# A change to a kernel

A Trainium2 kernel in raw Bass. Each change is traced through the code before it is run; then its result is given, and at the end why.

## The inputs

The reference program's inputs, by name, type and shape:

~~~text
L0_attn_x: float32 [1, 2048, 128]
L0_attn_Wq: float32 [16, 128]
L0_attn_bq: float32 [16]
L0_attn_Wk: float32 [16, 128]
L0_attn_bk: float32 [16]
L0_attn_Wv: float32 [128, 128]
L0_attn_bv: float32 [128]
L0_attn_gamma: float32 [1]
L0_ffn_gate_w: float32 [128, 64]
L0_ffn_gate_bias: float32 [64]
L0_ffn_all_gate_proj: float32 [64, 128, 96]
L0_ffn_all_up_proj: float32 [64, 128, 96]
L0_ffn_all_down_proj: float32 [64, 96, 128]
L0_ffn_sh_gate: float32 [128, 192]
L0_ffn_sh_up: float32 [128, 192]
L0_ffn_sh_down: float32 [192, 128]
L1_attn_W_off: float32 [128, 64]
L1_attn_b_off: float32 [64]
L1_attn_W_attn: float32 [128, 32]
L1_attn_b_attn: float32 [32]
L1_attn_W_out: float32 [128, 128]
L1_attn_b_out: float32 [128]
L1_ffn_gate_w: float32 [8, 128]
L1_ffn_gate_up_proj: float32 [8, 1024, 128]
L1_ffn_down_proj: float32 [8, 128, 512]
~~~

## The kernel

This version passes the check below. Parts that the changes do not touch are left out, as marked.

~~~python
import math
from contextlib import ExitStack
import concourse.bass as bass
import numpy as np
from concourse import mybir
P = 128
T = 2048
NT = T // P
BANK = 512
CH = 512
NC = T // CH
H = 8
DQK, DV = 2, 16
G = 2
HG = H // G
KROWS = 9 * DQK
KSC = KROWS + 3
EPS = 1e-5
E0, TOP0, SCALE0 = 64, 6, 2.5
E1, TOP1 = 8, 2
HP, PT = 32, 4
H0, SH = 96, 192
TILES0 = (T * TOP0 + E0 * (P - 1)) // P
PAIRS0 = (TILES0 + 1) // 2
BLOCKS0 = E0 * T // P
NXP = 6
NYP = 4
I1 = 512
ROUND = 1.5 * 2.0 ** 23
XW = P + 1 + E1
# ... lines 31 to 36 stand in the diff
PF_COLS = [("vx", P), ("vy", P), ("rows", 2 * P)]
PB_COLS = [("ud", 2 * P), ("selq", 2 * P), ("selk", 4 * P)]
def columns(cols):
    at, out = 0, {}
    for name, n in cols:
        out[name] = (at, at + n)
        at += n
    return out, at
FC, NF = columns(F32_COLS)
BC, NB = columns(BF_COLS)
PFC, NPF = columns(PF_COLS)
PBC, NPB = columns(PB_COLS)
DIRS = 32
PARTS = 3 * 2 * H * DQK
HIGH_PARTS, MIDDLE_PARTS = (1, 2, 4, 6), (3, 5, 7, 8)
def constants():
    c = {}
    p = np.arange(P)
    c["ident"] = c["identb"] = np.eye(P)
# ... lines 56 to 89 left out
    selw, sela, selb = np.zeros((P, 2, P)), np.zeros((P, 2, P)), np.zeros((P, 4, P))
    for m in range(2):
        selw[64 + 16 * m + p // 8, m, p] = 1
# ... lines 93 to 95 left out
    c["selw"], c["sela"], c["selb"] = selw.reshape(P, -1), sela.reshape(P, -1), selb.reshape(P, -1)
# ... lines 97 to 108 left out
def build(nc, a, out):
# ... lines 110 to 118 left out
    with ctx:
        def sb(name, shape, dt=f32, stack=ctx):
            return stack.enter_context(nc.sbuf_tensor(name, shape, dt))
        sems = {}
        def sem(name):
            if name not in sems:
                sems[name] = ctx.enter_context(nc.semaphore(name))
            return sems[name]
        CF = sb("CF", [P, NF])
        CB = sb("CB", [P, NB], bf16)
        X = sb("X", [P, NT, P])
# ... lines 130 to 157 left out
        slot0 = sb("slot0", [P, NT, TOP0], i32)
        slotc = sb("slotc", [P, NT, TOP0], i32)
        og = sb("og", [P, 16])
        wtok = sb("wtok", [P, NT, TOP0])
        PS = ctx.enter_context(nc.psum_tensor("PS", [P, 8 * BANK], f32))
        def cf(name, lo=0, hi=None):
            s, e = FC[name]
            return CF[:, s + lo:(s + hi if hi else e)]
# ... lines 166 to 174 left out
        def bank(b, n=1):
            return PS[:, b * BANK:(b + n) * BANK]
# ... lines 177 to 225 left out
        GB = sb("GB", [P, NT, TOP0, P], f32, home)
        home.close()
        low = ExitStack()
        sb("unused1", [P, 27488], f32, low)
        W1D = sb("W1D", [P, E1, I1 // P, P], f32, low)
        W1GU = sb("W1GU", [P, E1, 2 * I1], f32, low)
        low.close()
        lk = ExitStack()
        sb("unused2", [P, E0 * 2 * H0], f32, lk)
        OL = sb("OL", [P, 4, 2 * HP], f32, lk)
        TS = sb("TS", [P, NT, 3 * HP], f32, lk)
        ix = [sb(f"ix{i}", [P, 4, HP], f32, lk) for i in range(4)]
        lmax = sb("lmax", [P, 4, 8], f32, lk)
        TI = sb("TI", [2 * HP, T], bf16, lk)
        TW = sb("TW", [3 * HP, T], f32, lk)
        OH = [sb(f"OH{i}", [P, CH], f32, lk) for i in range(4)]
        WE = [sb(f"WE{i}", [P, CH], f32, lk) for i in range(2)]
        AW = [sb(f"AW{i}", [P, CH], f32, lk) for i in range(2)]
        PR = [sb(f"PR{i}", [P, CH], f32, lk) for i in range(2)]
# ... lines 245 to 251 stand in the diff
        key1 = sb("key1", [P, 4, E1], f32, lk)
        mask1 = sb("mask1", [P, 4, E1], f32, lk)
        MB = sb("MB", [P, NT, E1], bf16, lk)
        top1 = sb("top1", [P, 4, 8], f32, lk)
        rmax1 = sb("rmax1", [P, 4], f32, lk)
        root_off = sb("root_off", [P, 4], f32, lk)
        passed = sb("passed", [P, E1, NT], f32, lk)
        prod = sb("prod", [P, E1, E1], f32, lk)
        ntile = sb("ntile", [P, E1], f32, lk)
        upto = sb("upto", [P, E1], f32, lk)
        over = sb("over", [P, TILES1, 1 + E1], f32, lk)
        onehot = sb("onehot", [P, TILES1, E1], f32, lk)
        below1 = sb("below1", [1, TILES1, E1], f32, lk)
        tilef = sb("tilef", [1, 3, TILES1], f32, lk)
        tiles1 = sb("tiles1", [1, 2, TILES1], i32, lk)
        slot = sb("slot", [P, NT, TOP1], i32, lk)
        lk.close()
# ... lines 269 to 284 left out
        IN_FLIGHT = 3
# ... lines 286 to 301 left out
            c, g, half = ROUNDS[rnd]
            return rnd, c, g, half, n, hp
        def place_of(u):
            return u - ROUND_START[UNITS[u][0]]
        ACT_RELUS = (14, 25, 27, 31)
        LATE_RELUS = (18, 21, 25)
        def routing_place(u):
            rnd, c, g, half, n, hp = pair_of(u)
            if c >= 1 and half is None and g == 0:
                return place_of(u)
            return u - ROUND_START[HALVES] if half == 0 else -1
        def late_place(u):
            return u - ROUND_START[HALVES + 2] if pair_of(u)[3] == 1 else -1
        def sums_at(rnd):
            c, g, half = ROUNDS[rnd]
            return (6 + rnd % 2) * BANK if half is None else 6 * BANK + g * HALF
        def relu_on_act(u):
# ... lines 319 to 324 stand in the diff
            at = (2 * row + side) * P + i
            return nc.values_load_multi_w_load_instructions(
                table[0:1, at:at + n], engines=(engine,), min_val=0, max_val=top,
                skip_runtime_bounds_check_because="DVE bounds every number of the table to the blocks and experts there are")[1]
        @block.sync
        def _(sp):
            def load(dst, src, name="loaded"):
                sp.dma_start(dst, src).then_inc(sem(name), 16)
            def rows_in(q):
                load(X[:, 4 * q:4 * q + 4, :], a["x"][q * CH:(q + 1) * CH, :].rearrange("(t p) c -> p t c", p=P), f"rows_in{q}")
            rows_in(0)
            rows_in(2)
            load(CF[:, 0:P], a["consts"][:, 0:P], "qkv_loaded")
            load(wqk[:, :], a["wqk"], "qkv_loaded")
            load(bqk[:, :], a["bqk"], "qkv_loaded")
            load(wvt[:, :], a["wvt"], "qkv_loaded")
            load(bvb[:, :], a["bv"].partition_broadcast(P), "qkv_loaded")
# ... lines 342 to 396 left out
            sp.wait_ge(sem("scattered0"), 16 * NT * TOP0)
# ... lines 398 to 430 left out
        def _(pe):
            mm = nc.tensor.matmul
            ident = cf("ident")
            def turned(q):
                pe.wait_ge(sem("xn_ready"), q + 1)
                for t in range(4 * q, 4 * q + 4):
                    last = nc.tensor.transpose(PS[:, t * P:(t + 1) * P], XN[:, t, 0:P], ident)
# ... lines 438 to 446 left out
            def extents(c):
# ... lines 448 to 452 left out
                for g in range(G):
                    last = mm(bank(2 * (c % 2) + g), cp("ud", g)[0:PARTS, :], SPL[0:PARTS, c * CH:(c + 1) * CH], start=True, stop=True)
                last.then_inc(sem("extent_psum"), 1)
            def spread(n):
# ... lines 457 to 464 left out
                mm(bank(4 + n % 4), lhs, rhs, start=True, stop=True).then_inc(sem("spread"), 1)
# ... lines 466 to 506 left out
            for c in range(NC):
                mm(bank(4 + c), cb("identb"), QS[1][:, c * CH:(c + 1) * CH], start=True, stop=False, skip_group_check=True)
            pe.wait_ge(sem("bound_ready"), 4)
            for c in range(2, NC):
                mm(bank(c), cb("identb"), QS[0][:, c * CH:(c + 1) * CH], start=True, stop=False, skip_group_check=True)
            pe.wait_ge(sem("single_ready"), MR_READY)
            for g in range(G):
                for t in range(NT):
                    last = mm(PS[:, 4 * g * BANK + t * P:4 * g * BANK + (t + 1) * P], MR[:, g, t, :], cb("identb"),
                              start=(g == 0 and t < NT // 2), stop=True, skip_group_check=True)
                last.then_inc(sem("mrows_psum"), 1)
            def heads_of(u):
                rnd, c, g, half, n, hp = pair_of(u)
                for h in ((hp,) if half is None else range(2)):
                    for k in range(2):
                        r = slice(64 * k, 64 * k + 64)
                        o = bank(2 * (u % 3) + k)
# ... lines 524 to 528 left out
            def scores(u):
# ... lines 530 to 532 left out
                for o, keys, r, x, first in heads_of(u):
                    last = mm(o, keys, QS[g][r, x], start=first, stop=True, skip_group_check=not first)
                last.then_inc(sem("scores_done"), 1)
            def shifted(u):
# ... lines 537 to 541 left out
                for o, keys, r, x, first in heads_of(u):
                    last = mm(o, keys, QM[g][r, x], start=False, stop=True, skip_group_check=True)
                last.then_inc(sem("logits_done"), 1)
            def values(u):
# ... lines 546 to 553 left out
                for j in range(HG):
                    last = mm(PS[32 * j:32 * j + 32, at:at + HALF], VS[:, n, g * HG + j, :],
                              PB[u // 2 % 3][:, 2 * (j % 2) + j // 2, q], start=(n == 0 and hp == 0), stop=(n == NT - 1),
                              skip_group_check=True)
                last.then_inc(sem("values_done"), 1)
            def sums_turned(p, b):
# ... lines 560 to 565 left out
                for tt in range(2):
                    for g in range(G):
                        x = slice((2 * (p % 2) + tt) * P, (2 * (p % 2) + tt + 1) * P)
                        last = nc.tensor.transpose(PS[:, b * BANK + (2 * tt + g) * P:b * BANK + (2 * tt + g + 1) * P],
                                                   OT[g][:, x], ident)
                last.then_inc(sem("o_psum"), 1)
            def rows_turned(s, b):
# ... lines 573 to 575 left out
                for i in range(n):
                    last = nc.tensor.transpose(PS[:, b * BANK + i * P:b * BANK + (i + 1) * P], XN[:, t0 + i, 0:P], ident)
# ... lines 578 to 585 left out
            def counts0(s, b):
# ... lines 587 to 590 left out
                mm(o, cb("before"), chosen[:, t0:t0 + n, :].rearrange("p t e -> p (t e)"), start=True, stop=False,
                   skip_group_check=True)
                for i in range(n - 1):
                    mm(o[:, (i + 1) * E0:].rearrange("p (t e) -> p t e", e=E0), cb("onesb"),
                       chosen[:, t0 + i, :].unsqueeze(1).to_broadcast([P, n - 1 - i, E0]), start=False, stop=False,
                       skip_group_check=True)
                last = mm(o.rearrange("p (t e) -> p t e", e=E0), cb("onesb"), earlier[:, :].unsqueeze(1).to_broadcast([P, n, E0]),
                          start=False, stop=True, skip_group_check=True)
# ... lines 599 to 641 left out
            for t in range(2):
                mm(totals, cb("onesb"), chosen[:, NT - 2 + t, :], start=(t == 0), stop=False, skip_group_check=True)
            mm(totals, cb("onesb"), earlier[:, :], start=False, stop=True, skip_group_check=True).then_inc(sem("single_psum"), 1)
            pe.wait_ge(sem("single_ready"), TABLE_COLS)
            for k in range(2):
                for h in range(2):
                    last = mm(PS[0:1, 2 * BANK + (2 * k + h) * P:2 * BANK + (2 * k + h + 1) * P], tcol[:, k, h:h + 1], ident,
                              start=True, stop=True)
            last.then_inc(sem("table_psum"), 1)
            def pair_turned(i):
# ... lines 652 to 654 left out
                for k in range(2):
                    last = nc.tensor.transpose(PS[:, (i % 2) * BANK + k * P:(i % 2) * BANK + (k + 1) * P], XP[i % NXP][:, k, :], ident)
# ... lines 657 to 689 left out
                    pair_turned(i + 3)
                pair_down(i)
            def shared(q):
                x = slice(q * CH, (q + 1) * CH)
                for i in range(2):
                    u = 2 * q + i
                    if u >= 2:
                        pe.wait_ge(sem("shared_hidden"), u - 1)
                    for k, b, name in ((0, i, "shared_gate"), (1, 2 + i, "shared_up")):
                        mm(bank(b)[0:H0, :], wshg[:, k * SH + i * H0:k * SH + (i + 1) * H0], XT[:, x], start=True,
                           stop=True).then_inc(sem(name), 1)
            def shared_down(q):
                pe.wait_ge(sem("shared_hidden"), 2 * q + 2)
                if q >= 2:
                    pe.wait_ge(sem("shared_added"), q - 1)
                for t in range(4):
                    o = bank(4 + q % 2)[:, t * P:(t + 1) * P]
# ... lines 707 to 715 stand in the diff
            def chunk_turned(n, name, q, b):
                pe.wait_ge(sem(name), q + 1)
                if n >= 2:
                    pe.wait_ge(sem("rows_out"), n - 1)
                for i in range(4):
                    last = nc.tensor.transpose(PS[:, b * BANK + i * P:b * BANK + (i + 1) * P], XN[:, 4 * q + i, 0:P], ident)
                last.then_inc(sem("rows_turned"), 1)
            def offsets(q):
                pe.wait_ge(sem("rows_out"), TURN_OF_LOOKUP[q] + 1)
                if q >= 1:
                    pe.wait_ge(sem("ol_taken"), q)
                    pe.wait_ge(sem("filled_act"), 2 * q)
                for i in range(4):
                    last = mm(PS[:, BANK + i * 64:BANK + (i + 1) * 64], XT[:, (4 * q + i) * P:(4 * q + i + 1) * P], wol[:, :],
                              start=True, stop=True)
                last.then_inc(sem("ol_psum"), 1)
            def router1(q):
# ... lines 733 to 738 left out
            def counts1(q):
# ... lines 740 to 742 left out
                for t in range(4 * q):
                    mm(o, cb("onesb"), MB[:, t, :].unsqueeze(1).to_broadcast([P, 4, E1]), start=(t == 0), stop=False,
                       skip_group_check=True)
                pe.wait_ge(sem("chosen1"), q + 1)
                mm(o, cb("before"), MB[:, 4 * q:4 * q + 4, :], start=(q == 0), stop=False, skip_group_check=True)
                for i in range(3):
                    last = mm(o[:, i + 1:4, :], cb("onesb"), MB[:, 4 * q + i, :].unsqueeze(1).to_broadcast([P, 3 - i, E1]),
                              start=False, stop=(i == 2), skip_group_check=True)
                last.then_inc(sem("counts1_psum"), 1)
                if q == NC - 1:
                    for t in range(NT):
                        last = mm(totals1, cb("onesb"), MB[:, t, :], start=(t == 0), stop=(t == NT - 1), skip_group_check=True)
                    last.then_inc(sem("single_psum"), 1)
            def tables():
                pe.wait_ge(sem("single_ready"), DX_READY)
                mm(PS[:, 7 * BANK:7 * BANK + P], cf("ones"), wout[:, :], start=True, stop=True)
                mm(PS[:, 7 * BANK + P:7 * BANK + P + 8], cf("selx"), dx[:, :], start=True, stop=True).then_inc(sem("single_psum"), 1)
            def weights_turned(q):
                pe.wait_ge(sem("ts_ready"), q + 1)
                if q >= 1:
                    pe.wait_ge(sem("rows_out"), TURN_OF_ROUTER[q - 1] + 1)
                for i in range(4):
                    last = nc.tensor.transpose(PS[0:96, 2 * BANK + i * P:2 * BANK + (i + 1) * P], TS[:, 4 * q + i, :], ident)
                last.then_inc(sem("ts_psum"), 1)
            FILLS = [("b", 0), ("b", 1), ("b", 2), ("w", 0), ("b", 3), ("w", 1), ("a", 0), ("r", 0), ("a", 1), ("r", 1)]
            def fills(q):
                x = slice(q * CH, (q + 1) * CH)
                pe.wait_ge(sem("ti_ready"), 2 * q + 1)
                for kind, i in FILLS:
                    if q == NC - 1 and (kind, i) == ("r", 0):
# ... lines 773 to 781 stand in the diff
                        if i == 3:
                            pe.wait_ge(sem("filled_dve"), 9 * q + 1)
                        last = mm(bank(3 + i % 3), cb("selb")[0:32, i * P:(i + 1) * P], TI[0:32, x], start=True, stop=True)
                    elif kind == "a":
                        pe.wait_ge(sem("filled_dve"), 9 * q + 2 + i)
                        last = mm(bank(4 + i), cb("sela")[32:64, i * P:(i + 1) * P], TI[32:64, x], start=True, stop=True)
# ... lines 788 to 793 stand in the diff
                    last.then_inc(sem("fill_psum"), 1)
            def lookup(q):
                if q >= 1:
                    pe.wait_ge(sem("counts1_out"), q)
                pe.wait_ge(sem("filled_dve"), 9 * q + 9)
                for i in range(4):
                    o = PS[:, 7 * BANK + i:7 * BANK + i + 1]
                    last = mm(o, PR[0][:, i * P:(i + 1) * P], cf("ones", 0, 1), start=True, stop=True, skip_group_check=True)
                last.then_inc(sem("lookup_psum"), 1)
            for q in range(NC - 1):
                if q >= 1:
                    chunk_turned(TURN_OF_ROUTER[q - 1], "xn3_ready", q - 1, 2)
                chunk_turned(TURN_OF_LOOKUP[q], "xn2_ready", q, 0)
# ... lines 807 to 819 stand in the diff
            router1(NC - 2)
            pe.wait_ge(sem("filled_act"), 2 * NC - 2)
            spare_products(8)
            weights_turned(NC - 1)
            fills(NC - 1)
            lookup(NC - 1)
            pe.wait_ge(sem("filled_act"), 2 * NC)
            spare_products(10)
            chunk_turned(TURN_OF_ROUTER[NC - 1], "xn3_ready", NC - 1, 2)
            router1(NC - 1)
            counts1(NC - 1)
            def slots_turned(j):
                pe.wait_ge(sem(f"xg_loaded{j % NXG}"), 16 * (j // NXG + 1))
                if j >= 2:
                    pe.wait_ge(sem("turned_out"), j - 1)
                nc.tensor.transpose(PS[:, (j % 2) * BANK:(j % 2) * BANK + P], XG[j % NXG][:, 0:P], ident).then_inc(sem("turned"), 1)
            def gate_up(j):
                pe.wait_ge(sem("turned_out"), j + 1)
# ... lines 838 to 870 left out
        def _(act):
            A = nc.scalar.activation
# ... lines 873 to 877 left out
            def norm_out(q):
                act.wait_ge(sem("xt_psum"), q + 1)
                nc.scalar.copy(XT[:, q * CH:(q + 1) * CH], bank(q)).then_inc(sem("xt_ready"), 1)
            def high_part(c):
                x = slice(c * CH, (c + 1) * CH)
                act.wait_ge(sem("f_ready"), c + 1)
                nc.scalar.copy(TB[0][:, x], F[:, x]).then_inc(sem("part_ready"), 1)
            def middle_part(c):
                x = slice(c * CH, (c + 1) * CH)
                act.wait_ge(sem("rest1_ready"), c + 1)
                nc.scalar.copy(TB[1][:, x], F[:, x]).then_inc(sem("part_ready"), 1)
            def norm0_act(q):
                act.wait_ge(sem("xn_ready"), q)
                act.wait_ge(sem("norm_terms"), SHIFT_AT[q])
                for t in range(4 * q, 4 * q + 4):
                    last = A(XN[:, t, 0:P], X[:, t, :], ACT.Identity, bias=shift[:, t:t + 1], scale=rstd[:, t:t + 1])
                last.then_inc(sem("xn_ready"), 1)
            def values_out(c):
# ... lines 896 to 898 left out
                nc.scalar.copy(VS[:, 4 * c:4 * c + 4, :, 0:DV], bank(c).rearrange("p (t h d) -> p t h d", h=H, d=DV)).then_inc(
# ... lines 900 to 918 left out
            for n in range(24):
# ... lines 920 to 924 left out
                nc.scalar.copy(o[:, c * CH:(c + 1) * CH], bank(4 + n % 4)).then_inc(sem("copied"), 1)
            act.wait_ge(sem("mrows_psum"), 1)
            nc.scalar.copy(QM[0][:, T // 2:], bank(2, 2)).then_inc(sem("copied"), 1)
            act.wait_ge(sem("mrows_psum"), 2)
            nc.scalar.copy(QM[1][:, 0:T // 2], bank(4, 2)).then_inc(sem("copied"), 1)
            nc.scalar.copy(QM[1][:, T // 2:], bank(6, 2)).then_inc(sem("copied"), 1)
            def sums_out(rnd):
# ... lines 932 to 936 left out
                nc.scalar.copy(OT[g][:, x], PS[:, sums_at(rnd):sums_at(rnd) + x.stop - x.start]).then_inc(sem("sums_taken"), 1)
            def rows_out(s, b):
                t0, n = SUBS[s]
                act.wait_ge(sem("xt_psum"), NC + s + 1)
                nc.scalar.copy(XT[:, t0 * P:(t0 + n) * P], bank(b)[:, 0:n * P]).then_inc(sem("xt_ready"), 1)
            def gates0_out(s, b):
                act.wait_ge(sem("gates0_psum"), s + 1)
                A(sc[:, tiles_of(s), :], PS[:, b * BANK:b * BANK + SUBS[s][1] * E0].rearrange("p (t e) -> p t e", e=E0), ACT.Exp,
                  scale=-1.0).then_inc(sem("gates0_out"), 1)
            for u in range(N_PAIRS):
                rnd, c, g, half, n, hp = pair_of(u)
                r = place_of(u)
                if u + 1 < N_PAIRS and relu_on_act(u + 1):
                    act.wait_ge(sem("scores_done"), u + 2)
                    A(pair_banks(u + 1), pair_banks(u + 1), ACT.Relu, scale=4.0).then_inc(sem("act_relu_done"), 1)
# ... lines 952 to 954 left out
                if half is None:
                    A(PB[u // 2 % 3][:, 2 * hp:2 * hp + 2, :], pair_banks(u).rearrange("p (j q) -> p j q", j=2),
                      ACT.Exp).then_inc(sem("exp_done"), 1)
                else:
                    A(PB[u // 2 % 3][:, :, (u % 2) * HALF:(u % 2 + 1) * HALF].rearrange("p (h k) q -> p k h q", h=2),
# ... lines 960 to 973 left out
            def pair_out(i):
# ... lines 975 to 977 left out
                nc.scalar.copy(YP[i % NYP][:, :, :], PS[:, (6 + i % 2) * BANK:(6 + i % 2) * BANK + 2 * P].rearrange(
# ... lines 979 to 983 left out
                    blocks = numbers(mybir.EngineType.Activation, 1, 1, i, 4, BLOCKS0)
                if i >= NXP:
                    act.wait_ge(sem("pair_turned"), i - NXP + 1)
                act.dma_start(XP[i % NXP][:, 1, :], slots0_dram[ds(blocks[i % 4], 1)].squeeze(0)).then_inc(
                    sem(f"xp_loaded{i % NXP}"), 16)
            act.wait_ge(sem("table_ready"), 1)
            act.wait_ge(sem("scattered0"), 16 * NT * TOP0)
            for i in range(NXP):
                odd_in(i)
            for i in range(PAIRS0):
                act.wait_ge(sem("pair_gates"), i + 1)
                if i >= 2:
                    act.wait_ge(sem("pair_hidden"), i - 1)
                A(SP2[i % 2][:, 0:2 * P], PS[0:H0, (2 + i % 2) * BANK:(2 + i % 2) * BANK + 2 * P], ACT.Silu).then_inc(
                    sem("pair_silu"), 1)
                if i + NXP < PAIRS0:
                    odd_in(i + NXP)
# ... lines 1001 to 1007 stand in the diff
                A(SHS[u % 2], bank(u % 2)[0:H0, :], ACT.Silu).then_inc(sem("shared_silu"), 1)
            def chunk_out(n, q, b):
                act.wait_ge(sem("rows_turned"), n + 1)
                nc.scalar.copy(XT[:, q * CH:(q + 1) * CH], bank(b)).then_inc(sem("rows_out"), 1)
            table_turn = iter(range(1, 12))
            def table_ahead(function):
                A(epsc[:, next(table_turn):][:, :1], epsc[:, 0:1], function)
            def deviation(name, q):
                t = slice(4 * q, 4 * q + 4)
                act.wait_ge(sem(name), q + 1)
                A(rstd[:, t], moments[:, t, 1], ACT.Sqrt, bias=epsc[:, 0:1]).then_inc(sem("deviations"), 1)
            def router1_exp(q):
                t = slice(4 * q, 4 * q + 4)
                act.wait_ge(sem("router1_ready"), q + 1)
                A(pr1[:, t, :], pr1[:, t, :], ACT.Exp).then_inc(sem("scores1_ready"), 1)
            def lookup_exp(q):
                t = slice(4 * q, 4 * q + 4)
                act.wait_ge(sem("logits_ready"), q + 1)
                A(TS[:, t, 64:96], TS[:, t, 64:96], ACT.Exp).then_inc(sem("exps_ready"), 1)
            def lookup_out(q):
                x = slice(q * CH, (q + 1) * CH)
                act.wait_ge(sem("ts_psum"), q + 1)
                nc.scalar.copy(TI[:, x], PS[0:64, 2 * BANK:3 * BANK]).then_inc(sem("ti_ready"), 1)
                nc.scalar.copy(TW[64:96, x], PS[64:96, 2 * BANK:3 * BANK]).then_inc(sem("ti_ready"), 1)
                for m in range(2):
# ... lines 1033 to 1039 stand in the diff
                    deviation("moments3", q - 1)
                deviation("moments2", q)
                table_ahead(ACT.Exp)
                if q >= 1:
                    chunk_out(TURN_OF_ROUTER[q - 1], q - 1, 2)
                chunk_out(TURN_OF_LOOKUP[q], q, 0)
# ... lines 1046 to 1052 stand in the diff
            table_ahead(ACT.Exp)
            chunk_out(TURN_OF_LOOKUP[NC - 1], NC - 1, 0)
            chunk_out(TURN_OF_ROUTER[NC - 2], NC - 2, 2)
            lookup_exp(NC - 1)
            router1_exp(NC - 2)
            lookup_out(NC - 1)
            table_ahead(ACT.Sqrt)
            deviation("moments3", NC - 1)
            table_ahead(ACT.Exp)
            chunk_out(TURN_OF_ROUTER[NC - 1], NC - 1, 2)
            router1_exp(NC - 1)
            def weights_placed(j):
                expert = act.value_load(tiles1[0:1, 0, j:j + 1], min_val=0, max_val=E1 - 1)
                if j >= 2:
                    act.wait_ge(sem("up_done"), j - 1)
                nc.scalar.copy(WB[j % 2][:, :], W1GU[:, ds(expert, 1), :].squeeze(1)).then_inc(sem("w_placed"), 1)
            act.wait_ge(sem("w1_loaded"), 32 * E1)
            act.wait_ge(sem("experts_known"), 1)
            weights_placed(0)
            weights_placed(1)
            for j in range(TILES1):
# ... lines 1074 to 1076 left out
                A(SG[j % 2][:, :], bank(2 + 2 * (j % 2)), ACT.Silu).then_inc(sem("gate_silu"), 1)
# ... lines 1078 to 1080 left out
        def _(pool):
# ... lines 1082 to 1145 left out
            def chunk_scatter(s, first, last, pace):
# ... lines 1147 to 1149 left out
                for n in range(first, last):
                    t, k = SUBS[s][0] + n // TOP0, n % TOP0
# ... lines 1152 to 1162 left out
            for s in range(NC - 1):
# ... lines 1164 to 1168 left out
                if s < NC - 2:
                    chunk_scatter(s, 0, 4 * TOP0, 4)
# ... lines 1171 to 1181 left out
            chunk_scatter(3, 8, 2 * TOP0, None)
            chunk_scatter(4, 0, 2 * TOP0, None)
# ... lines 1184 to 1200 left out
            def gathers(q, first, last):
                for n in range(first, last):
                    t, k = 4 * q + n // TOP0, n % TOP0
                    g = TOP0 * t + k
                    if g >= IN_FLIGHT:
                        pool.wait_ge(sem(f"gathered{g % IN_FLIGHT}"), 16 * (g // IN_FLIGHT))
                    gp.indirect_dma_start(GB[:, t, k, :], None, y0_dram.rearrange("b p d -> (b p) d"),
                                          bass.IndirectOffsetOnAxis(ap=slotc[:, t, k:k + 1], axis=0)).then_inc(
                                              sem(f"gathered{g % IN_FLIGHT}"), 16)
# ... lines 1210 to 1217 left out
            gathers(0, 0, 4 * TOP0)
            for q in range(1, NC):
                gathers(q, 0, TOP0)
                gathers(q, TOP0, 4 * TOP0)
# ... lines 1222 to 1236 left out
        def _(dve):
            v = nc.vector
            TS_, TT, STT = v.tensor_scalar, v.tensor_tensor, v.scalar_tensor_tensor
# ... lines 1240 to 1245 left out
            def step(ins):
                dve.wait_ge(sem("dve_step"), marked(ins))
# ... lines 1248 to 1272 left out
            v.tensor_copy(padrow[:, P:P + 1].bitcast(i32), cf("tok", NT, NT + 1)).then_inc(sem("pad_ready"), 1)
# ... lines 1274 to 1278 left out
            def rest(c):
                x = slice(c * CH, (c + 1) * CH)
                dve.wait_ge(sem("part_ready"), HIGH_PARTS[c])
                STT(F[:, x], TB[0][:, x], cf("psel")[0:PARTS, 0:1], F[:, x], ALU.mult, ALU.add).then_inc(sem("rest1_ready"), 1)
            def split(c):
                x = slice(c * CH, (c + 1) * CH)
                dve.wait_ge(sem("part_ready"), MIDDLE_PARTS[c])
                STT(SPL[0:PARTS, x], TB[1][:, x], cf("psel")[0:PARTS, 1:2], F[:, x], ALU.mult, ALU.add).then_inc(
# ... lines 1287 to 1299 left out
            for c in range(NC):
                dve.wait_ge(sem("extent_psum"), c + 1)
                v.reduce_max(ext[:, :, c], bank(2 * (c % 2), 2).rearrange("p (g k) -> p g k", g=G), AX.X).then_inc(
# ... lines 1303 to 1307 left out
            v.tensor_copy(XN[:, :, P:P + 1].bitcast(i32), cf("tok", 0, NT).unsqueeze(2)).then_inc(sem("rows_ready"), 1)
            dve.wait_ge(sem("single_psum"), CORNERS_PSUM)
            step(v.tensor_copy(vtb[:, :], PS[:, 0:G * P]))
            step(STT(vtx[:, :], vtb[:, :], cf("ksel")[:, 0:1], PS[:, 0:G * P], ALU.mult, ALU.add))
            step(v.tensor_copy(vtb[:, :], vtx[:, :]))
            STT(VV[:, :], vtb[:, :], cf("ksel")[:, 1:2], vtx[:, :], ALU.mult, ALU.add).then_inc(sem("single_ready"), 1)
            bound, above, rest = (small[:, i, :] for i in range(3))
            for i in range(4):
                dve.wait_ge(sem("bound_psum"), i + 1)
                v.reduce_max(bound[:, i * 32:(i + 1) * 32],
                             bank(2 * (i % 2), 2).rearrange("p (a b) -> p a b", b=DIRS), AX.X).then_inc(sem("bound_ready"), 1)
            dve.wait_ge(sem("bound_ready"), 4)
            step(STT(above, bound, 5.0, bound, ALU.mult, ALU.max))
# ... lines 1321 to 1328 left out
            TT(QM[0][:, 0:T // 2], bank(0, 2), QS[0][:, 0:T // 2], ALU.add).then_inc(sem("single_ready"), 1)
            def sums_scaled(p, b):
# ... lines 1331 to 1333 left out
                o = bank(b).rearrange("p (a b) -> p a b", b=32)
                step(v.reciprocal(og[:, :], o[:, :, DV]))
                STT(TQ[:, (p % 2) * 2 * P:(p % 2 + 1) * 2 * P].rearrange("p (a b) -> p a b", b=DV), o[:, :, 0:DV], gam[:, 0:1],
# ... lines 1337 to 1350 left out
            def chunk_choose(s):
# ... lines 1352 to 1356 left out
                step(v.memset(top8[:, 0:n, TOP0:8], -3e38))
# ... lines 1358 to 1361 left out
            def chunk_slots(s, b):
# ... lines 1363 to 1365 left out
                TT(keyed[:, t, :], PS[:, b * BANK:b * BANK + n * E0].rearrange("p (t e) -> p t e", e=E0),
                   cf("base0").unsqueeze(1).to_broadcast([P, n, E0]), ALU.add).then_inc(sem("counts0_out"), 1)
# ... lines 1368 to 1372 left out
                TS_(slot0[:, t, :], tops[:, t, 0:TOP0], -1.0, None, ALU.add).then_inc(sem("slots0_ready"), 1)
# ... lines 1374 to 1425 left out
            def tiles_counted():
# ... lines 1427 to 1429 left out
                step(TT(passed0[:, :, :], PS[:, 0:E0].unsqueeze(2).to_broadcast([P, E0, NT]),
                        cf("k16").unsqueeze(1).to_broadcast([P, E0, NT]), ALU.is_gt))
# ... lines 1432 to 1435 left out
            def table_columns():
                jno = cf("jno")
# ... lines 1438 to 1444 left out
                step(STT(tcol[:, 1, :], tcol[:, 2, :], float(T // P), tcol[:, 4, :], ALU.mult, ALU.add))
                TS_(tcol[:, 1, :], tcol[:, 1, :], float(BLOCKS0), None, ALU.min).then_inc(sem("single_ready"), 1)
            def rows_found():
                step(STT(delta[:, :], scan[0][:, E0 - 1:2 * E0 - 1], float(P), cf("base0"), ALU.mult, ALU.subtract))
                step(STT(keyed[:, :, :], keyed[:, :, :], 1.0, delta[:, :].unsqueeze(1).to_broadcast([P, NT, E0]), ALU.add, ALU.add))
# ... lines 1450 to 1453 left out
                TS_(slotc[:, :, :], tops[:, :, 0:TOP0], -1.0, None, ALU.add).then_inc(sem("slotc_ready"), 1)
# ... lines 1455 to 1464 left out
            match = chosen[:, :, :].rearrange("p t e -> p (t e)").bitcast(f32)[:, 0:TOP0 * E0].rearrange("p (k e) -> p k e", e=E0)
            MATCHES = 3 * NT + 5
            match_mark = 0
            def weights_matched(n):
# ... lines 1469 to 1472 left out
                if n < 3 * NT:
                    if part == 0:
                        ins = TT(match, keyed[:, t, :].unsqueeze(1).to_broadcast([P, TOP0, E0]),
                                 tops[:, t, 0:TOP0].unsqueeze(2).to_broadcast([P, TOP0, E0]), ALU.is_equal)
                    elif part == 1:
                        ins = TT(match, match, sc[:, t, :].unsqueeze(1).to_broadcast([P, TOP0, E0]), ALU.mult)
                    else:
                        ins = v.reduce_sum(wtok[:, t, :], match, AX.X)
                elif n == 3 * NT:
                    ins = v.reduce_sum(rsum0[:, :], wtok[:, :, :], AX.X)
# ... lines 1483 to 1488 left out
                else:
                    ins = TT(wtok[:, :, :], wtok[:, :, :], rsum0[:, :].unsqueeze(2).to_broadcast([P, NT, TOP0]), ALU.mult)
# ... lines 1491 to 1500 left out
                if i + 3 < PAIRS0:
                    pair_turned_out(i + 3)
                if 2 <= i < 2 + MATCHES:
                    weights_matched(i - 2)
            dve.wait_ge(sem("dve_step"), match_mark)
            dve.wait_ge(sem("pair_down"), PAIRS0)
            def shared_hidden(q):
                for i in range(2):
                    u = 2 * q + i
                    dve.wait_ge(sem("shared_silu"), u + 1)
                    dve.wait_ge(sem("shared_up"), u + 1)
                    if u >= 2:
                        dve.wait_ge(sem("shared_down"), u // 2)
                    TT(SHH[i], bank(2 + i)[0:H0, :], SHS[i], ALU.mult).then_inc(sem("shared_hidden"), 1)
            def shared_added(q):
                dve.wait_ge(sem("shared_down"), q + 1)
                TT(X[:, 4 * q:4 * q + 4, :], X[:, 4 * q:4 * q + 4, :], bank(4 + q % 2).rearrange("p (t c) -> p t c", c=P),
# ... lines 1518 to 1527 stand in the diff
                    last = v.bn_aggr(moments[:, t, :], stats[:, t, :])
                last.then_inc(sem(name), 1)
            def scaled(n, q, name):
                t = slice(4 * q, 4 * q + 4)
                dve.wait_ge(sem("deviations"), n + 1)
                step(v.reciprocal(rstd[:, t], rstd[:, t]))
                step(STT(root_off[:, :], rstd[:, t], -0.5, rstd[:, t], ALU.mult, ALU.mult))
                step(STT(root_off[:, :], moments[:, t, 1], EPS, root_off[:, :], ALU.add, ALU.mult))
                step(STT(rstd[:, t], root_off[:, :], 1.5, rstd[:, t], ALU.add, ALU.mult))
                for t in range(4 * q, 4 * q + 4):
                    last = TS_(XN[:, t, 0:P], X[:, t, :], moments[:, t, 0:1], rstd[:, t:t + 1], ALU.subtract, ALU.mult)
                last.then_inc(sem(name), 1)
            def lookup_index(q):
                t = slice(4 * q, 4 * q + 4)
                if q == 0:
                    dve.wait_ge(sem("rows_out"), 1)
                    TS_(dx[:, :], cf("amask"), XT[:, 0:1], None, ALU.mult).then_inc(sem("single_ready"), 1)
# ... lines 1545 to 1553 left out
                step(STT(mag, off, -1.0, off, ALU.mult, ALU.max))
# ... lines 1555 to 1557 left out
                step(STT(adj, idx, ROUND, mag, ALU.subtract, ALU.is_gt))
                step(STT(mag, idx, ROUND, adj, ALU.subtract, ALU.subtract))
# ... lines 1560 to 1570 left out
                STT(TS[:, t, 0:32], TS[:, t, 32:64], -16.0, idx, ALU.mult, ALU.add).then_inc(sem("ts_ready"), 1)
            def lookup_tables():
                dve.wait_ge(sem("single_psum"), TABLES_PSUM)
                v.tensor_copy(cw[:, :], PS[:, 7 * BANK:7 * BANK + P])
                TT(BD[:, :].rearrange("p (h q) -> p h q", q=8), PS[:, 7 * BANK + P:7 * BANK + P + 8].unsqueeze(1).to_broadcast([P, 8, 8]),
                   cf("bdmask").rearrange("p (h q) -> p h q", q=8), ALU.mult).then_inc(sem("single_ready"), 1)
            def filled(q, between=None):
                t = slice(4 * q, 4 * q + 4)
                for d in range(4):
                    dve.wait_ge(sem("fill_psum"), 8 * q + d + 1)
                    TS_(OH[d][:, :], bank(3 + d % 3), cf("bval"), None, ALU.is_equal).then_inc(sem("filled_dve"), 1)
                for i in range(2):
                    dve.wait_ge(sem("fill_psum"), 8 * q + 5 + 2 * i)
                    dve.wait_ge(sem("filled_act"), 2 * q + i + 1)
                    STT(AW[i][:, :], bank(4 + i), cf("aval"), WE[i][:, :], ALU.is_equal, ALU.mult).then_inc(sem("filled_dve"), 1)
                    if i == 0 and between is not None:
                        between()
                TT(X[:, t, :], X[:, t, :], boutb[:, :].unsqueeze(1).to_broadcast([P, 4, P]), ALU.add).then_inc(sem("x_biased"), 1)
                for i in range(2):
                    dve.wait_ge(sem("fill_psum"), 8 * q + 6 + 2 * i)
                    dve.wait_ge(sem("filled_dve"), 9 * q + 5 + i)
                    TT(PR[i][:, :], bank(2 * i), AW[i][:, :], ALU.mult).then_inc(sem("filled_dve"), 1)
                dve.wait_ge(sem("filled_dve"), 9 * q + 8)
                TT(PR[0][:, :], PR[0][:, :], PR[1][:, :], ALU.add).then_inc(sem("filled_dve"), 1)
            def looked_up(q):
                t = slice(4 * q, 4 * q + 4)
                dve.wait_ge(sem("lookup_psum"), q + 1)
                dve.wait_ge(sem("x_biased"), q + 1)
                for i in range(4):
                    last = STT(X[:, 4 * q + i, :], cw[:, :], PS[:, 7 * BANK + i:7 * BANK + i + 1], X[:, 4 * q + i, :], ALU.mult, ALU.add)
                last.then_inc(sem("x_lookup"), 1)
                dve.wait_ge(sem("x_lookup"), q + 1)
                for i in range(4 * q, 4 * q + 4):
                    last = v.bn_stats(stats[:, i, :], X[:, i, :])
                step(last)
# ... lines 1606 to 1628 left out
            def router1_slots(q):
                t = slice(4 * q, 4 * q + 4)
                dve.wait_ge(sem("counts1_psum"), q + 1)
                TT(key1[:, :, :], PS[:, 7 * BANK + 64:7 * BANK + 64 + 4 * E1].rearrange("p (t e) -> p t e", e=E1),
                   cf("base0", 0, E1).unsqueeze(1).to_broadcast([P, 4, E1]), ALU.add).then_inc(sem("counts1_out"), 1)
# ... lines 1634 to 1643 left out
            for i in range(4):
                combined(0, i)
                if i < 2:
                    shared_hidden(2 + i)
                    shared_added(2 + i)
            moments_of(0, "moments2")
            step(v.memset(over[:, :, 0:1], 1.0))
            for q in range(NC - 1):
                if q >= 1:
                    scaled(TURN_OF_ROUTER[q - 1], q - 1, "xn3_ready")
                scaled(TURN_OF_LOOKUP[q], q, "xn2_ready")
                if q >= 1:
                    router1_logits(q - 1)
                combined(q + 1, 0)
                if q >= 1:
                    router1_chosen(q - 1)
                lookup_index(q)
                if q >= 1:
                    router1_slots(q - 1)
# ... lines 1663 to 1681 stand in the diff
            router1_logits(NC - 2)
            router1_chosen(NC - 2)
            filled(NC - 1, lambda: router1_slots(NC - 2))
            looked_up(NC - 1)
            moments_of(NC - 1, "moments3")
            scaled(TURN_OF_ROUTER[NC - 1], NC - 1, "xn3_ready")
            router1_logits(NC - 1)
            router1_chosen(NC - 1)
            router1_slots(NC - 1)
            dve.wait_ge(sem("single_psum"), TOTALS1)
            step(TT(passed[:, :, :], PS[:, 5 * BANK:5 * BANK + E1].unsqueeze(2).to_broadcast([P, E1, NT]),
                    cf("k16").unsqueeze(1).to_broadcast([P, E1, NT]), ALU.is_gt))
            step(v.reduce_sum(ntile[:, :], passed[:, :, :], AX.X))
            step(TT(prod[:, :, :], ntile[:, :].unsqueeze(1).to_broadcast([P, E1, E1]),
                    cf("tri").rearrange("p (a b) -> p a b", b=E1), ALU.mult))
            step(v.reduce_sum(upto[:, :], prod[:, :, :], AX.X))
            tileno = cf("tileno")
# ... lines 1699 to 1704 left out
            step(STT(tilef[:, 2, :], tilef[:, 0, :], float(NT), tilef[:, 1, :], ALU.mult, ALU.add))
# ... lines 1706 to 1722 left out
            for j in range(TILES1):
# ... lines 1724 to 1729 left out
                TT(HT[j % 2][:, :], bank(3 + 2 * (j % 2)), SG[j % 2][:, :], ALU.mult).then_inc(sem("hidden_done"), 1)
# ... lines 1731 to 1744 left out
def _layout(i):
# ... lines 1746 to 1749 left out
    for part in range(3):
        for n, w, b, scale in ((0, "L0_attn_Wk", "L0_attn_bk", 1.0), (1, "L0_attn_Wq", "L0_attn_bq", 0.2 / math.sqrt(DQK))):
            r = slice((2 * part + n) * H * DQK, (2 * part + n + 1) * H * DQK)
            wqk[:, r], bqk[r, 0], bqk[r, 1] = f[w].T, f[b], scale
# ... lines 1754 to 1780 left out
~~~

## The check

Each version is built for the chip and then run in the instruction-level simulator with its race detector on. The run must end, and the outputs must be finite and agree with the reference within bounds. A version can fail by a data race, a semaphore race, a deadlock, NaN or inf, wrong values, a read of memory that it has not written, or a refusal by the build. The simulator fills memory that was never written with NaN and refuses most reads of bytes that still belong to an earlier tile.

## Change 1, to the kernel above

~~~diff
--- before.py
+++ after.py
@@ -31,6 +31,7 @@
 TILES1 = (T * TOP1 + E1 * (P - 1)) // P
 BLOCKS1 = E1 * T // P
 NXG = 7
+NDG = 3
 F32_COLS = [("ident", P), ("ksel", 2), ("psel", 2), ("bval", 1), ("aval", 1), ("selx", P), ("amask", 8),
             ("bdmask", 64), ("ones", P), ("selw", 2 * P), ("k16", NT), ("tri", E1 * E1), ("tileno", TILES1), ("tok", NT + 1), ("base0", E0), ("jno", 2)]
 BF_COLS = [("identb", P), ("selb", 4 * P), ("sela", 2 * P), ("before", P), ("onesb", P)]
@@ -245,7 +246,7 @@
         SHS, SHH = ([OH[2 * k + i][0:H0, :] for i in range(2)] for k in range(2))
         dx = sb("dx", [P, 8], f32, lk)
         BD = sb("BD", [P, P // 2], f32, lk)
-        routed = sb("routed", [P, P], f32, lk)
+        DG = sb("DG", [P, NDG, TOP0, P], f32, lk)
         cw = sb("cw", [P, P], f32, lk)
         pr1 = sb("pr1", [P, NT, E1], f32, lk)
         pm1 = sb("pm1", [P, 4, E1], f32, lk)
@@ -319,6 +320,8 @@
             return routing_place(u) in ACT_RELUS or late_place(u) in LATE_RELUS
         def relus(u, on_act):
             return sum(relu_on_act(w) == on_act for w in range(u + 1))
+        def routed_sums():
+            return PS[:, 6 * BANK:6 * BANK + P]
         def pair_banks(u):
             return bank(2 * (u % 3), 2)
         def numbers(engine, row, side, i, n, top):
@@ -707,9 +710,22 @@
                     for i in range(2):
                         last = mm(o, SHH[i][:, t * P:(t + 1) * P], wshd[:, i, :], start=(i == 0), stop=(i == 1))
                 last.then_inc(sem("shared_down"), 1)
+            def routed(t):
+                pe.wait_ge(sem("weights_spread"), t + 1)
+                if t >= 1:
+                    pe.wait_ge(sem("routed_added"), t)
+                for k in range(TOP0):
+                    g = TOP0 * t + k
+                    pe.wait_ge(sem(f"gathered{g % IN_FLIGHT}"), 16 * (g // IN_FLIGHT + 1))
+                    last = mm(routed_sums(), DG[:, t % NDG, k, :], GB[:, t, k, :], start=(k == 0), stop=(k == TOP0 - 1),
+                              skip_group_check=True)
+                last.then_inc(sem("routed_psum"), 1)
             for q in range(NC):
                 shared(q)
                 shared_down(q)
+                if q >= 1:
+                    routed(q - 1)
+            routed(NC - 1)
             def spare_products(n):
                 for _ in range(n):
                     mm(bank(6), cb("onesb"), cb("selb"), start=True, stop=True)
@@ -773,9 +789,7 @@
                         counts1(q - 1)
                     if kind == "w":
                         pe.wait_ge(sem("ti_ready"), 2 * q + 2)
-                        if i == 0 and q >= 1:
-                            pe.wait_ge(sem("filled_act"), 2 * q - 1)
-                        mm(bank(6 if i == 0 else 1), cf("selw")[64:96, i * P:(i + 1) * P], TW[64:96, x], start=True,
+                        mm(bank(2 if i == 0 else 1), cf("selw")[64:96, i * P:(i + 1) * P], TW[64:96, x], start=True,
                            stop=True).then_inc(sem("weights_psum"), 1)
                         continue
                     if kind == "b":
@@ -788,6 +802,8 @@
                     else:
                         pe.wait_ge(sem("single_ready"), TABLES_READY)
                         pe.wait_ge(sem("filled_dve"), 9 * q + 2 + 2 * i)
+                        if i == 1:
+                            pe.wait_ge(sem("filled_act"), 2 * q + 1)
                         o = bank(2 * i)
                         mm(o[0:64, :], BD[:, :], OH[2 * i][:, :], start=True, stop=True, skip_group_check=True)
                         last = mm(o[64:P, :], BD[:, :], OH[2 * i + 1][:, :], start=True, stop=True, skip_group_check=True)
@@ -807,13 +823,17 @@
                 if q >= 1:
                     router1(q - 1)
                 offsets(q)
+                routed(4 * q + 4)
                 if q == 0:
                     tables()
                 else:
                     counts1(q - 1)
                 weights_turned(q)
+                routed(4 * q + 5)
                 fills(q)
+                routed(4 * q + 6)
                 lookup(q)
+                routed(4 * q + 7)
             chunk_turned(TURN_OF_LOOKUP[NC - 1], "xn2_ready", NC - 1, 0)
             chunk_turned(TURN_OF_ROUTER[NC - 2], "xn3_ready", NC - 2, 2)
             offsets(NC - 1)
@@ -1001,7 +1021,18 @@
                 if i >= 1:
                     pair_out(i - 1)
             pair_out(PAIRS0 - 1)
+            def weights_spread(t):
+                if t >= NDG:
+                    act.wait_ge(sem("routed_psum"), t - NDG + 1)
+                for k in range(TOP0):
+                    last = A(DG[:, t % NDG, k, :], cf("ident"), ACT.Identity, scale=wtok[:, t, k:k + 1])
+                last.then_inc(sem("weights_spread"), 1)
             for u in range(2 * NC):
+                if u == 2:
+                    act.wait_ge(sem("gathered0"), 16)
+                    weights_spread(0)
+                if u >= 4:
+                    weights_spread(u - 3)
                 act.wait_ge(sem("shared_gate"), u + 1)
                 if u >= 2:
                     act.wait_ge(sem("shared_hidden"), u - 1)
@@ -1033,7 +1064,7 @@
                     act.wait_ge(sem("weights_psum"), 2 * q + m + 1)
                     if q >= 1:
                         act.wait_ge(sem("filled_dve"), 9 * (q - 1) + 5 + m)
-                    nc.scalar.copy(WE[m][:, :], bank(6 if m == 0 else 1)).then_inc(sem("filled_act"), 1)
+                    nc.scalar.copy(WE[m][:, :], bank(2 if m == 0 else 1)).then_inc(sem("filled_act"), 1)
             table_ahead(ACT.Sqrt)
             for q in range(NC - 1):
                 if q >= 1:
@@ -1046,7 +1077,10 @@
                 if q >= 1:
                     router1_exp(q - 1)
                 lookup_exp(q)
+                weights_spread(4 * q + 5)
                 lookup_out(q)
+                for t in range(4 * q + 6, min(4 * q + 9, NT)):
+                    weights_spread(t)
                 table_ahead(ACT.Sqrt)
             deviation("moments2", NC - 1)
             deviation("moments3", NC - 2)
@@ -1518,10 +1552,9 @@
                    ALU.add).then_inc(sem("shared_added"), 1)
             def combined(q, i):
                 t = 4 * q + i
-                for k in range(TOP0):
-                    g = TOP0 * t + k
-                    dve.wait_ge(sem(f"gathered{g % IN_FLIGHT}"), 16 * (g // IN_FLIGHT + 1))
-                    step(STT(X[:, t, :], GB[:, t, k, :], wtok[:, t, k:k + 1], X[:, t, :], ALU.mult, ALU.add))
+                dve.wait_ge(sem("routed_psum"), t + 1)
+                TT(X[:, t, :], X[:, t, :], routed_sums(), ALU.add).then_inc(sem("routed_added"), 1)
+                dve.wait_ge(sem("routed_added"), t + 1)
                 step(v.bn_stats(stats[:, t, :], X[:, t, :]))
             def moments_of(q, name):
                 for t in range(4 * q, 4 * q + 4):
@@ -1663,19 +1696,12 @@
                 combined(q + 1, 1)
                 if q == 0:
                     lookup_tables()
-                if q < NC - 2:
-                    filled(q)
-                    combined(q + 1, 2)
-                    looked_up(q)
-                    moments_of(q, "moments3")
-                    combined(q + 1, 3)
-                    moments_of(q + 1, "moments2")
-                else:
-                    filled(q, lambda: combined(NC - 1, 2))
-                    combined(q + 1, 3)
-                    moments_of(q + 1, "moments2")
-                    looked_up(q)
-                    moments_of(q, "moments3")
+                filled(q)
+                combined(q + 1, 2)
+                looked_up(q)
+                moments_of(q, "moments3")
+                combined(q + 1, 3)
+                moments_of(q + 1, "moments2")
             scaled(TURN_OF_LOOKUP[NC - 1], NC - 1, "xn2_ready")
             scaled(TURN_OF_ROUTER[NC - 2], NC - 2, "xn3_ready")
             lookup_index(NC - 1)
~~~

### Trace

1. The hunks, in order.
- `NDG = 3`: a constant.
- `routed` [P,P] f32 becomes `DG` [P,3,6,128] f32 on stack `lk`; every later `lk` tensor moves up.
- `routed_sums()`: bank 6, columns 0–127.
- PE `routed(t)`: reads `DG`, `GB`; waits `weights_spread`, `routed_added`, `gathered*`; increments `routed_psum`. Calls follow the shared products.
- `fills` "w" 0: bank 6 becomes bank 2 and its `filled_act` wait goes; "r" 1 gains `filled_act` ≥ 2q+1.
- PE main loop: `routed(4q+4..4q+7)`.
- ACT `weights_spread(t)`: writes `DG`, with calls among the shared units.
- ACT `lookup_out`: `WE[0]` from bank 2.
- ACT main loop: spreads 4q+5 to 4q+8.
- DVE `combined`: one add from bank 6.
- DVE main loop: the last trip takes the ordinary order.

2. Space. Does the growth push `lk` into `W1D` or `GB`? Bytes per partition: `unused2` 49152, `OL` 1024, `TS` 6144, `ix` 2048, `lmax` 128, `TI` 4096, `TW` 8192, `OH` 8192, `WE`, `AW`, `PR` 12288, `dx` and `BD` 288: 91552. `DG` adds 9216, giving 100768. `cw`, `pr1`, `pm1` add 1152; `key1` to `slot` add about 6312. The end is near 108232. `unused1` is 27488·4 = 109952, so `W1D` starts above it. `W1D` plus `W1GU` is 49152, which is also the size of `GB`. Where `GB` starts is in left-out lines.

3. `DG` lies at about 91552–100768, over bytes of the closed `experts` stack. Could layer-0 buffers there still be read when ACT first writes `DG`? ACT reaches `u == 2` after `pair_out(PAIRS0 - 1)` and then waits `gathered0` ≥ 16. The first gather reads `y0_dram`, so it must follow the block stores; its own wait is left out. All 16 increments of that gather mean it has landed. The wait covers the stores and the down products before them.

4. ACT now reads `wtok`, which DVE writes. MATCHES = 53, and the last match is at i = 54 of PAIRS0 = 80. `pair_out(79)` depends on the last down product, which depends on a DVE product issued well after i = 54. The Trainium skill (PSUM page) gives the VectorE queue as strict FIFO, and the last wtok operation stands far ahead of that product. The later completion therefore covers it. `wtok` is on `ctx`, not on `home`, so its bytes stay.

5. Operands. `A(DG[...], cf("ident"), ACT.Identity, scale=wtok[:, t, k:k + 1])` is an f32 [P,1] scale, as `rstd` is elsewhere. The result is a diagonal matrix, equal to its transpose, so `mm` gives w[p]·GB[p,:]. Both operands are f32 in SBUF, and the output is 128 f32 columns in one bank. Could one row spoil others by 0·NaN? Each tile's 128 rows are all gathered before the product, and each was added to X before, so all must be finite.

6. `routed(t)` accumulation: start at k = 0, stop at k = 5, one group in bank 6. Nothing else opens a group there between k = 0 and 5, because the six products are consecutive on PE. Each product waits `gathered{g%3}` ≥ 16·(g//3+1): g = 0 needs 16, g = 95 needs 512 on `gathered2`. The pool issues gather g+3 only after that same value, so no other increments can meet the wait.

7. Bank 6 neighbours. `pair_out` last reads it before ACT reaches `weights_spread(0)`. `spare_products` writes the whole bank: could it run over sum 15 before DVE reads it? PE first passes `chunk_turned(TURN_OF_LOOKUP[NC - 1], "xn2_ready", NC - 1, 0)`, which needs `xn2_ready` = 4; that follows `combined(3,3)` on DVE. It cannot. Between tiles `pe.wait_ge(sem("routed_added"), t)` holds the next start until DVE has read.

8. `DG` reuse: slot t%3. Spread 3 waits `routed_psum` ≥ 1, spread 8 waits 6, spread 15 waits 13; each means that routed(t−3) has completed. MATMULs complete in program order (TensorE page), so the increment on k = 5 covers all six.

9. Shared phase, order by hand. ACT: spread 0 at u = 2, 1 at u = 4, 2 at u = 5, 3 at u = 6, 4 at u = 7. PE: shared 0, shared 1, routed 0, shared 2, routed 1, shared 3, routed 2, routed 3. Does spread 4 at u = 7, waiting `routed_psum` ≥ 2, lock? routed(1) precedes shared(3) and needs `routed_added` ≥ 1 from `combined(0,0)`, which DVE runs before `shared_hidden(2)`. `shared_added(2)` needs down 2, which PE issues before routed(1). `combined(0,1)` takes sum 1 and precedes `shared_hidden(3)`. No cycle.

10. Main loop, q = 0. PE: turn, offsets, routed 4, tables, weights_turned, routed 5, fills, routed 6, lookup, routed 7. Routed 4 uses spread 4 and `routed_added` 4. DVE: `combined(1,0)`, `lookup_index`, `combined(1,1)`, `lookup_tables`, filled, `combined(1,2)`, looked_up, `combined(1,3)`. ACT: `lookup_exp`, spread 5 (`routed_psum` ≥ 3), `lookup_out`, spreads 6, 7, 8 (4, 5, 6). Routed 5 comes after `ts_ready`, needing added 5; DVE then frees fills through `lookup_tables`. Routed 6 needs added 6, from `combined(1,1)`. Routed 7 needs added 7, and DVE's `looked_up` needs only lookup, issued before it. All advance.

11. q = 1: spread 9 needs 7 sums, spread 12 needs 10, and routed 9 stands after weights_turned, while the ACT wait comes after `lookup_out`. `router1_slots(0)` needs counts1(0), issued after routed 8; DVE's `combined(2,0)` has already taken that. q = 2: `min(4 * q + 9, NT)` gives spreads 14, 15 after 13; routed 12–15 all have a spread. On DVE, `moments3` of 2 now precedes `moments2` of 3. ACT waits for the latter first, then the former; both arrive without needing those deviations, so the swap is harmless.

12. Bank 2. weights_turned writes it and ACT copies it twice, each raising `ti_ready`. "w" waits 2q+2, so both reads are done before the new write. ACT then copies bank 2 into `WE[0]`. Could "r" 1 overwrite early? `pe.wait_ge(sem("filled_act"), 2 * q + 1)` stops it until that copy completes. DVE reads "r" 1 before `filled_dve` 9q+8; the next bank-2 turn waits `xn3_ready`, later on DVE. The bank of `router1` is left out, but bank 2 is turned into and copied around it.

13. DVE self-order. `combined` waits `routed_added` ≥ t+1 before `bn_stats` reads X, replacing the last removed `step`. The old first read of X had only a gather wait, and the new PE wait gives no less. The `step` on `bn_stats` remains.

14. No fault survives. The riskiest new access is the first write of `DG` over `experts` bytes, closed by `act.wait_ge(sem("gathered0"), 16)`; after it comes "r" 1 into bank 2, closed by the `filled_act` wait. The remaining doubt is the unseen layout of `home`. The forecast is a pass.

Verdict before the run: it passes the check (chance of passing: 82 in 100).

### Result

The version passed the check. It also gave the right result on a Trainium2 chip.

## Why change 1 passed

A near version read memory that it had not written, or went out of bounds:

~~~text
RuntimeError: Attempt to read data for sbuf tensor W1D (id: 108) accessed memory that's potentially conflicting with
  - below1 (line 122, 
~~~

From that version to this one:

~~~diff
--- before.py
+++ after.py
@@ -32,5 +32,5 @@
 BLOCKS1 = E1 * T // P
 NXG = 7
-NDG = 4
+NDG = 3
 F32_COLS = [("ident", P), ("ksel", 2), ("psel", 2), ("bval", 1), ("aval", 1), ("selx", P), ("amask", 8),
             ("bdmask", 64), ("ones", P), ("selw", 2 * P), ("k16", NT), ("tri", E1 * E1), ("tileno", TILES1), ("tok", NT + 1), ("base0", E0), ("jno", 2)]
~~~

The tightest place is the byte sum under `W1D`, and `NDG = 3` keeps it right. `unused1` puts `W1D` 27488·4 = 109952 bytes above the point where `low` starts; `lk` starts at the same point after `low.close()`.

On `lk`, everything before `DG` is 91552 bytes. With three slots `DG` takes 3·6·128·4 = 9216, giving 100768; `cw`, `pr1` and `pm1` bring it to 101920. The names from `key1` to `slot` add 6312, with `TILES1` = 39. The end is 108232, which leaves 1720 bytes (allocator padding is not printed).

The near version has `NDG = 4`, one slot or 3072 bytes more. Then `below1` runs from 109148 to 110396 and crosses 109952, and `slot` ends at 111304. The simulator refused the read of `W1D` and named `below1`, as that sum predicts. The rule, that bytes overwritten through another tensor may not be read as `W1D`, comes from the check and its message; the addresses come from the code.

Sharing three slots is safe because `act.wait_ge(sem("routed_psum"), t - NDG + 1)` makes spread t wait for sum t−3.

The trace in hindsight. The forecast was right. Step 2 decided it: its 91552, 100768 and 108232 recount correctly, and `W1D` at 109952 stays clear by 1720 bytes. The near run's message fits step 2's address for `W1D`, but says nothing of where `GB` starts. Step 14 ranked the first write of `DG` as riskiest, while the near run broke on the total that step 2 had closed.

Step 3 rested on the left-out wait before the gathers, step 4 on FIFO order and a left-out product, step 12 partly on the unseen bank of `router1`. The pass settles these doubts for the race detector on this version.

To carry over. When a change enlarges a buffer on a stack that shares addresses with another stack's later tensors, add both stacks in bytes from their common start, down to the last small tensor, for the exact slot count.
